# A change to a kernel

A Trainium2 kernel in raw Bass. Each change is traced through the code before it is run; then its result is given, and at the end why.

## The inputs

From the reference program:

~~~python
kernel_name = 'mk_gps_d1_gnn_r8_b8b90d'
~~~

The reference program's inputs, by name, type and shape:

~~~text
x: float32 [6250, 256]
src: int32 [206250]
dst: int32 [206250]
edge_weight: float32 [206250]
L0_gnn_W6: float32 [256, 256]
L0_gnn_b6: float32 [256]
L0_gnn_W7: float32 [256, 256]
L0_gnn_b7: float32 [256]
L0_gnn_Wp: float32 [256, 256]
L0_gnn_bp: float32 [256]
L0_mix_wq: float32 [256, 256]
L0_mix_wk: float32 [256, 256]
L0_mix_wv: float32 [256, 256]
L0_mix_wo: float32 [256, 256]
L0_mix_bo: float32 [256]
L0_mix_ln_k_g: float32 [64]
L0_mix_ln_k_b: float32 [64]
L0_mix_ln_v_g: float32 [64]
L0_mix_ln_v_b: float32 [64]
L0_ffn_Wr: float32 [256, 8]
L0_ffn_br: float32 [8]
L0_ffn_W1: float32 [8, 256, 512]
L0_ffn_b1: float32 [8, 512]
L0_ffn_W2: float32 [8, 512, 256]
L0_ffn_b2: float32 [8, 256]
L0_ffn_gamma: float32 [256]
L0_ffn_beta: float32 [256]
~~~

## The kernel

This version passes the check below. Parts that the changes do not touch are left out, as marked.

~~~python
import concourse.bass as bass
from concourse import mybir
from contextlib import ExitStack
N = 6250
D = 256
E = 206250
NE = 8
F = 512
CAPACITY = 977.0
P = 128
W = 32
QT = 4
R = 125
NT = N // R
HI = -(-N // P)
AW = max(HI * P, N + W)
# ... lines 17 to 23 stand in the diff
PD = 14
RT = 7
HR = NT * RT
ZB = 96
SL = 64
CR = 1000
SP_ = 2 * SL + P
RQ = 6
TW = 258
# ... lines 33 to 35 left out
CHUNKS = [(c, min(4, NT - c)) for c in range(0, NT, 4)]
NC = len(CHUNKS)
# ... lines 38 to 40 left out
DB = 8
NA = 5
GW = 16
RG = -(-T // GW)
RB = 2
# ... lines 46 to 52 stand in the diff
AP_ = NT * P
BATCHES = [(t, min(DB, T - t)) for t in range(0, T, DB)]
BUILD_AT = {}
for _d in range(ND):
    for _t in range(KT):
        BUILD_AT.setdefault(_d * PD + _t * PD // KT, []).append(_d * KT + _t)
MULT_AT = {}
for _d in range(ND):
# ... lines 61 to 98 stand in the diff
        s = max(s, ready_step((i + 1) * R))
        at[s] = i
# ... lines 101 to 113 left out
        at = ready_step((CHUNKS[c][0] + CHUNKS[c][1]) * R)
# ... lines 115 to 117 left out
    at = ready_step((CHUNKS[NC - 2][0] + CHUNKS[NC - 2][1]) * R)
    plan += [(at, [seg]) for seg in a[:4]]
    a = a[4:]
    at = ready_step(N)
# ... lines 122 to 124 left out
    for at, segs in plan:
# ... lines 126 to 129 left out
STREAM_AT = stream_steps()
STEPS1 = max(STREAM_AT) + 1
Y_STEPS = 3 * NT + 1
# ... lines 133 to 140 stand in the diff
fp32 = mybir.dt.float32
i32 = mybir.dt.int32
# ... lines 143 to 151 stand in the diff
def gnn_block(nc, srcT, srcR, dstT, dstR, dstO, wO, wT, x, W6, b6, W7, b7, Wp, bp, wkvT, woT, wq, bo, lng, lnb,
              Wr, br, W1, b1, W2, b2, gamma, beta, need, out):
    ctx = ExitStack()
    with ctx:
        def sb(name, shape, dt=fp32):
            return ctx.enter_context(nc.sbuf_tensor(name, shape, dt))
        def dram(name, shape, dt=fp32):
            return nc.dram_tensor(name, shape, dt, kind="Internal").ap()
        def sem(name):
            return ctx.enter_context(nc.semaphore(name))
        t1 = dram("t1", [N, TW])
# ... lines 163 to 171 left out
        src = sb("src", [P, T], i32)
        srcf = src[:, :].bitcast(fp32)
        rel = sb("rel", [P, T])
        wn = sb("wn", [P, T])
        accb = sb("accb", [P, 3 * (CR + SP_)])
        acc = accb[:, 0:2 * (CR + SP_)].rearrange("p (h n) -> p h n", h=2)
        degr = accb[0:1, 2 * (CR + SP_):3 * (CR + SP_)]
        xb = sb("xb", [P, NT * XC])
        X = xb[:, :].rearrange("p (t c) -> p t c", c=XC)
        ab = sb("ab", [P, 2 * AP_ + 8])
        A = [ab[0:R, k * AP_:(k + 1) * AP_].rearrange("p (h c) -> p h c", c=P) for k in range(2)]
        A1 = [ab[0:R, k * AP_ + 1:(k + 1) * AP_ + 1].rearrange("p (h c) -> p h c", c=P) for k in range(2)]
        ringb = sb("ringb", [P, RQ * QT * TW])
        msg = ringb[:, :].rearrange("p (s c) -> p s c", c=TW)
        Sb = sb("Sb", [P, 3, QT, W])
        Eq = sb("Eq", [P, 2, QT, W])
        wn4 = sb("wn4", [P, 2, QT])
        mbuf = sb("mbuf", [P, 2056])
# ... lines 190 to 196 stand in the diff
        Lb = mlb[:, 2 * MLS * HR:2 * MLS * (HR + R)].rearrange("p (s c) -> p s c", c=R)
        iof = sb("iof", [P, max(HR, P)])
        pidx = sb("pidx", [P, 1])
        ident = sb("ident", [P, P])
        fold = sb("fold", [P, W])
        ones = sb("ones", [P, P])
# ... lines 203 to 218 left out
        xt = kvb[:, 0:2 * D].rearrange("p (k d) -> p k d", d=D)
        xT = kvb[:, 2 * D:2 * D + 4 * R].rearrange("p (k h c) -> p k h c", k=2, h=2)
        kvs = kvb[:, 4 * D:6 * D]
# ... lines 222 to 226 left out
        mv = sb("mv", [P, 2, LNB, 2])
# ... lines 228 to 234 stand in the diff
        rt = sb("rt", [1, 16, NE])
        rti = rt[0:1, 13, 0:2].bitcast(i32)
# ... lines 237 to 250 left out
        dT = ringb[:, 0:T].bitcast(i32)
# ... lines 252 to 259 left out
        hot_hi = hotb[:, :, DB * R:DB * (R + NT)].rearrange("p r (j c) -> p r j c", j=DB)
# ... lines 261 to 275 stand in the diff
        dOx = dOf.bitcast(i32)
        wOx = mbuf[0:RG, 0:GW * P + 2]
# ... lines 278 to 286 left out
        bdt = ab[:, AP_:AP_ + D].rearrange("p (h c) -> p h c", h=2)
# ... lines 288 to 297 left out
        F2 = ring(ab, 2 * 8 * 4 * R, RF)
# ... lines 299 to 306 stand in the diff
            return ap[i * R:(i + 1) * R, 0:D]
# ... lines 308 to 314 stand in the diff
        s_dig, s_pc, s_st = (sem(k) for k in ("s_dig", "s_pc", "s_st"))
        s_hh, s_hl, s_wa, s_wp, s_dm = (sem(k) for k in ("s_hh", "s_hl", "s_wa", "s_wp", "s_dm"))
        s_nv, s_nsq, s_nx = (sem(k) for k in ("s_nv", "s_nsq", "s_nx"))
        s_qb, s_rel = sem("s_qb"), sem("s_rel")
        s_dcp, s_dsum, s_rsd, s_flag = (sem(k) for k in ("s_dcp", "s_dsum", "s_rsd", "s_flag"))
        s_g = [sem(f"s_g{i}") for i in range(RQ)]
        s_eq, s_S, s_mm, s_cp, s_tr, s_add, s_dad, s_pass = (
            sem(k) for k in ("s_eq", "s_S", "s_mm", "s_cp", "s_tr", "s_add", "s_dad", "s_pass"))
        s_xs, s_M, s_L, s_az, s_bld, s_ev, s_r0, s_mul, s_lc, s_tc = (
            sem(k) for k in ("s_xs", "s_M", "s_L", "s_az", "s_bld", "s_ev", "s_r0", "s_mul", "s_lc", "s_tc"))
# ... lines 325 to 329 left out
        l_t2 = [sem("l_t2_0"), sem("l_t2_1")]
        l_xr, l_w2, l_rdi, l_rb = (sem(k) for k in ("l_xr", "l_w2", "l_rdi", "l_rb"))
        l_ap = [sem(f"l_ap{k}") for k in range(5)]
        s_bd, s_mp, s_ma = sem("s_bd"), sem("s_mp"), sem("s_ma")
        l_yx, l_y = [sem("l_yx0"), sem("l_yx1")], [sem("l_y0"), sem("l_y1")]
        s_yad, s_ybo = sem("s_yad"), sem("s_ybo")
# ... lines 336 to 351 left out
        def loads_of(n, parity):
            return (n + 1 - parity) // 2
# ... lines 354 to 371 left out
        def slot_of(t):
            s = next(at for at, b in BUILD_AT.items() if t in b)
            return s % 2 * MLS + BUILD_AT[s].index(t)
        def r0_before(t):
            return t - -(-t // KT)
        def pe_program(e):
# ... lines 378 to 396 left out
            def kv(s):
                n = s - FIRST
                i, ph = divmod(n, 5)
# ... lines 400 to 408 stand in the diff
                if ph == 0:
                    e.wait_ge(l_kx[k], 16 * loads_of(i + 1, k))
# ... lines 411 to 424 left out
            def hidden(i, s, slowly):
# ... lines 426 to 430 left out
                if not slowly:
# ... lines 432 to 434 left out
                    e.matmul(PS[4][0:R, P - 2:P - 1], degr[:, c0:c0 + R], ones[0:1, 0:1], start=True, stop=True)
                for h in range(2):
# ... lines 437 to 472 stand in the diff
# ... lines 473 to 496 left out
            def sums(L, s):
# ... lines 498 to 501 left out
                if s in FIN_AT:
                    dense_turn(L, FIN_AT[s])
                for t in b[:1]:
# ... lines 505 to 512 stand in the diff
# ... lines 513 to 626 left out
            with e.If(flag != 0):
# ... lines 628 to 633 stand in the diff
# ... lines 634 to 684 left out
        def dve_program(e):
# ... lines 686 to 704 left out
            def norm_x(n):
                b, ph = divmod(n, 9)
                k = b % 2
                if n < 0 or b >= NB:
                    return
                if ph == 0:
                    e.wait_ge(l_x[k], 16 * loads_of(b + 1, k))
                    for t in range(LNB):
                        e.bn_stats(st[0:R, k, t, :], X[0:R, LNB * b + t, 0:D]).then_inc(s_nv, 1)
                if ph == 1:
                    e.wait_ge(s_nv, 13 * b + 5)
                    for t in range(LNB):
                        e.bn_aggr(mv[0:R, k, t, :], st[0:R, k, t, :]).then_inc(s_nv, 1)
                if ph == 3:
                    e.wait_ge(s_nsq, b + 1)
                    e.reciprocal(rs[0:R, k, :], rs[0:R, k, :]).then_inc(s_nv, 1)
                if ph == 4:
                    e.wait_ge(s_nv, 13 * b + 11)
                    e.tensor_tensor(mv[0:R, k, :, 0], mv[0:R, k, :, 0], rs[0:R, k, :], ALU.mult).then_inc(s_nv, 1)
# ... lines 724 to 736 stand in the diff
            tc = tq[:, 0:ND]
            def tile_bounds(n):
                if n == 0:
                    e.wait_ge(l_dR, 16)
# ... lines 741 to 759 stand in the diff
                    e.wait_ge(s_qb, 7)
                    e.scalar_tensor_tensor(rel[:, TS:T], hi_f[:, TS:T], float(RT), rel[:, TS:T], ALU.mult,
                                           ALU.add).then_inc(s_qb, 1)
                if n == 14:
                    e.wait_ge(s_qb, 8)
                    e.tensor_copy(srcf[:, TS:T], lo_f[:, TS:T]).then_inc(s_rel, 1)
# ... lines 766 to 779 stand in the diff
            def worst(k, ap):
                e.tensor_reduce(sv[0:1, k:k + 1], ap, AX.X, ALU.max).then_inc(s_st, 1)
            def checks(n):
# ... lines 783 to 786 left out
                if n == 21:
                    e.wait_ge(s_qb, 16)
                    worst(0, tq)
# ... lines 790 to 796 stand in the diff
                    worst(1, tq)
# ... lines 798 to 804 stand in the diff
                    worst(2, tq)
                    worst(9, tt2[:, 0:ND])
# ... lines 807 to 813 stand in the diff
                    worst(3, tc)
# ... lines 815 to 833 stand in the diff
# ... lines 834 to 836 left out
                e.tensor_tensor(hot_hi[:, r, 0:n, :], iof[:, 0:NT].unsqueeze(1).to_broadcast([P, n, NT]),
# ... lines 838 to 847 stand in the diff
# ... lines 848 to 921 left out
            def hidden(i, slowly):
# ... lines 923 to 935 left out
                e.memset(acc[:, :, c0:c0 + R], 0.0).then_inc(s_hz, 1)
                e.memset(degr[:, c0:c0 + R], 0.0).then_inc(s_hz, 1)
# ... lines 938 to 952 stand in the diff
                                rel[:, QT * j:QT * j + QT].unsqueeze(2).to_broadcast([P, QT, W]),
                                ALU.is_equal).then_inc(s_eq, 1)
            def weigh_S(L, j):
                qi, slot = L * NQ + j, j % RQ
                if L == 0:
                    e.wait_ge(s_g[slot], 64 * (j // RQ + 1))
                    e.tensor_tensor(wn4[:, j % 2, :], wn[:, QT * j:QT * j + QT], msg[:, slot * QT:slot * QT + QT, D + 1],
                                    ALU.mult).then_inc(s_eq, 1)
                    e.wait_ge(s_eq, 2 * j + 2)
                    by = wn4[:, j % 2, :]
                else:
                    e.wait_ge(s_eq, 2 * NQ + j + 1)
                    by = wn[:, QT * j:QT * j + QT]
                if qi >= 3:
                    e.wait_ge(s_mm, qi - 2)
                e.tensor_tensor(Sb[:, qi % 3, :, :], Eq[:, j % 2, :, :], by.unsqueeze(2).to_broadcast([P, QT, W]),
                                ALU.mult).then_inc(s_S, 1)
            def settled_window():
# ... lines 971 to 992 stand in the diff
                e.tensor_tensor(o, o, PS[3][:, 0:2 * P].rearrange("p (h c) -> p h c", h=2), ALU.add).then_inc(s_add, 1)
# ... lines 994 to 999 left out
            def hots(s):
                b = BUILD_AT.get(s)
                if not b:
                    return
                if builds_before(s - 1):
                    e.wait_ge(s_bld, builds_before(s - 1))
                n, o, c0 = len(b), s % 2 * MLS, TS + b[0]
                e.tensor_tensor(Mb[:, o:o + n, :], iof[:, 0:HR].unsqueeze(1).to_broadcast([P, n, HR]),
                                rel[:, c0:c0 + n].unsqueeze(2).to_broadcast([P, n, HR]), ALU.is_equal).then_inc(s_M, 1)
                for k in range(n):
                    e.tensor_scalar(Lb[:, o + k, :], iof[:, 0:R], srcf[:, c0 + k:c0 + k + 1], wn[:, c0 + k:c0 + k + 1],
                                    ALU.is_equal, ALU.mult).then_inc(s_L, 1)
            def first_column(t):
                d, k = divmod(t, KT)
                if k == 0:
                    if d >= 2:
# ... lines 1016 to 1029 stand in the diff
                e.sem_clear(w_v)
            def slow_tile(L, col, rows):
# ... lines 1032 to 1096 left out
            with e.If(flag != 0):
# ... lines 1098 to 1100 left out
                for s in range(STEPS0):
                    if s - 1 in HID_AT:
                        hidden(HID_AT[s - 1], True)
# ... lines 1104 to 1130 stand in the diff
            e.wait_ge(l_as[1], 16 * loads_of(ND, 1))
            e.memset(bdt[:, :, :], 0.0).then_inc(s_bd, 1)
# ... lines 1133 to 1139 stand in the diff
            e.wait_ge(s_bd, 6)
            def side_y(n):
# ... lines 1142 to 1144 left out
                    return
# ... lines 1146 to 1151 stand in the diff
            def stream(c, seg, slowly):
# ... lines 1153 to 1203 left out
            with e.If(flag != 0):
                slow_sums(1)
                e.tensor_copy(slow[:, 9:10], iof[:, 0:1]).then_inc(s_pass, 1)
                for s in range(STEPS1):
                    side_y(s - FIRST)
# ... lines 1209 to 1224 stand in the diff
                e.tensor_copy(slow[:, 9:10], iof[:, 0:1]).then_inc(s_pass, 1)
            done = [0]
# ... lines 1227 to 1316 left out
        def act_program(e):
            e.wait_ge(l_w, 16)
            e.wait_ge(s_const, 8)
            def norm_x(n):
                b, ph = divmod(n, 9)
                k = b % 2
                if n < 0 or b >= NB:
                    return
                if ph == 1:
                    e.wait_ge(s_nv, 13 * b + 10)
                    e.activation(rs[0:R, k, :], mv[0:R, k, :, 1], ACT.Sqrt, bias=eps5[0:R, :]).then_inc(s_nsq, 1)
                for t in {6: (0, 1), 7: (2, 3), 8: (4,)}.get(ph, ()):
                    if t == 0:
                        e.wait_ge(s_nv, 13 * b + 13)
                    row = X[0:R, LNB * b + t, 0:D]
                    e.activation(row, row, ACT.Identity, bias=mv[0:R, k, t, 0:1], scale=rs[0:R, k, t:t + 1]).then_inc(s_nx, 1)
            for c, (t0, n) in enumerate(BATCHES):
                r = c % RD
                e.wait_ge(s_hh, c + 1)
# ... lines 1336 to 1342 stand in the diff
            e.wait_ge(s_flag, 1)
            flag = e.value_load(flg[0:1, 0:1], min_val=0, max_val=1)
# ... lines 1345 to 1366 left out
            def hidden(i, slowly):
                row = hid[0:R, i % 2, :]
                e.wait_ge(s_hadd, i + 1)
                if slowly:
# ... lines 1371 to 1382 stand in the diff
                if L * ND + d >= 1:
                    e.wait_ge(s_tc, L * ND + d)
                e.activation(agd[:, 0:wd], PS[3][:, 0:wd], ACT.Copy).then_inc(s_lc, 1)
# ... lines 1386 to 1407 stand in the diff
# ... lines 1408 to 1429 left out
            with e.If(flag != 0):
# ... lines 1431 to 1438 left out
                for s in range(STEPS0):
                    if s - 1 in HID_AT:
                        hidden(HID_AT[s - 1], True)
# ... lines 1442 to 1449 stand in the diff
# ... lines 1450 to 1490 left out
            with e.If(flag != 0):
# ... lines 1492 to 1494 left out
                for s in range(STEPS1):
                    side_y(s - FIRST)
                    for c, seg in STREAM_AT.get(s, ()):
# ... lines 1498 to 1505 stand in the diff
                    if s + 1 in FIN_AT:
                        lift_chunk(1, FIN_AT[s + 1])
# ... lines 1508 to 1523 left out
        def pool_program(e):
# ... lines 1525 to 1535 left out
            def neighbours(n):
                m, a_ = divmod(n, 4)
                if n < 0 or m > 3:
                    return
                o, w_ = 512 * a_, 512 + (m in (0, 3) and a_ == 3)
                if n == 0:
                    e.wait_ge(s_dig, 9)
                    e.wait_ge(s_qb, 2)
                if a_ == 0 and m:
                    e.wait_ge(s_pc, n)
                if m == 0:
                    e.tensor_tensor(diff[:, o:o + w_], dOf[:, o + 1:o + w_ + 1], dOf[:, o:o + w_], ALU.subtract).then_inc(s_pc, 1)
                if m == 1:
                    e.tensor_tensor(prod[:, o:o + w_], diff[:, o:o + w_], diff[:, o + 1:o + w_ + 1], ALU.mult).then_inc(s_pc, 1)
                if m == 2:
                    e.tensor_tensor(psq[:, o:o + w_], prod[:, o:o + w_], prod[:, o:o + w_], ALU.mult).then_inc(s_pc, 1)
                if m == 3:
                    e.tensor_tensor(pair[:, o:o + w_], wOx[:, o:o + w_], wOx[:, o + 1:o + w_ + 1], ALU.add).then_inc(s_pc, 1)
            for c, (t0, n) in enumerate(BATCHES):
                if n > NA:
                    e.wait_ge(s_hh, c + 1)
# ... lines 1557 to 1565 stand in the diff
            e.wait_ge(s_dm, len(BATCHES))
# ... lines 1567 to 1589 left out
        def sp_program(e):
            e.dma_start(src[:, :], srcT).then_inc(l_src, 16)
            e.dma_start(wn[:, :], wT).then_inc(l_w, 16)
            for b in range(2):
# ... lines 1594 to 1602 stand in the diff
            e.dma_start(LNG, lng.rearrange("a d -> (a d)").partition_broadcast(P)).then_inc(l_wts, 16)
            e.dma_start(LNB_, lnb.rearrange("a d -> (a d)").partition_broadcast(P)).then_inc(l_wts, 16)
# ... lines 1605 to 1649 left out
            for s in range(STEPS0):
# ... lines 1651 to 1655 left out
                if s - 1 in HID_AT:
                    i = HID_AT[s - 1]
                    e.wait_ge(s_hrl, i + 1)
                    e.dma_start(tile_rows(t2, i), hid[0:R, i % 2, :]).then_inc(l_t2[i % 2], 16)
# ... lines 1660 to 1665 stand in the diff
                e.dma_start(X[0:R, NT // 5 * p:NT // 5 * (p + 1), 0:D],
                            t2[N // 5 * p:N // 5 * (p + 1), :].rearrange("(t p) d -> p t d", p=R)).then_inc(l_xr, 16)
# ... lines 1668 to 1671 left out
# ... lines 1672 to 1688 stand in the diff
# ... lines 1689 to 1830 left out
~~~

## The check

Each version is built for the chip and then run in the instruction-level simulator with its race detector on. The run must end, and the outputs must be finite and agree with the reference within bounds. A version can fail by a data race, a semaphore race, a deadlock, NaN or inf, wrong values, a read of memory that it has not written, or a refusal by the build. The simulator fills memory that was never written with NaN and refuses most reads of bytes that still belong to an earlier tile.

## Change 1, to the kernel above

~~~diff
--- before.py
+++ after.py
@@ -17,7 +17,11 @@
 TR = -(-E // P)
 ND = 18
 KT = 30
-NQ = -(-(TR - KT * ND) // QT)
+GR = 6
+GT = GR * QT
+NG = -(-(TR - KT * ND) // GT)
+NQ = NG * GR
+NR = NG * QT
 T = KT * ND + QT * NQ
 TS = QT * NQ
 TD = KT * ND
@@ -46,7 +50,6 @@
 CW = 4 * D
 RF = 3
 FIRST = 6
-NG = 10
 MLS = 3
 HK = R + 2 * NT
 XC = D + 1
@@ -61,38 +64,44 @@
     for _k in range(NT):
         MULT_AT.setdefault((_d + 1) * PD + _k * PD // NT, []).append((_d, _k))
 FIN_AT = {(d + 2) * PD: d for d in range(ND)}
-JD = [(d + 2) * PD - 3 for d in range(ND)]
-assert JD[-1] <= NQ and max(len(b) for b in BUILD_AT.values()) <= MLS
+JD = [((d + 2) * PD - 3) // GR for d in range(ND)]
+assert JD[-1] <= NG and max(len(b) for b in BUILD_AT.values()) <= MLS
 ORDER = []
-for _j in range(NQ + 1):
+for _j in range(NG + 1):
     ORDER += [("c", d) for d in range(ND) if JD[d] == _j]
-    if _j < NQ:
-        ORDER.append(("q", _j))
+    if _j < NG:
+        ORDER.append(("g", _j))
 FIRST_TILE = {}
 _t = 0
 for _u in ORDER:
     FIRST_TILE[_u] = _t
-    _t += QT if _u[0] == "q" else KT
+    _t += GT if _u[0] == "g" else KT
 assert _t == T
-UNITS = [("q", j) for j in range(NQ)] + [("c", d) for d in range(ND)]
-COLUMNS = [FIRST_TILE[u] + k for u in UNITS for k in range(QT if u[0] == "q" else KT)]
-LO_MIN = {u: int(FIRST_TILE[u] * P * N / E) - SL for u in UNITS}
-LO_MAX = {u: LO_MIN[u] + 2 * SL for u in UNITS}
-ORIGIN = {u: max(LO_MIN[u], 0) // CR * CR for u in UNITS}
-LAST = max(NQ - 1, max(FIN_AT))
+for _g in range(NG):
+    for _j in range(QT):
+        FIRST_TILE["r", QT * _g + _j] = FIRST_TILE["g", _g] + GR * _j
+COLUMNS = [FIRST_TILE["r", QT * g + j] + r for g in range(NG) for r in range(GR) for j in range(QT)]
+COLUMNS += [FIRST_TILE["c", d] + k for d in range(ND) for k in range(KT)]
+PARTS = [("r", j) for j in range(NR)] + [("c", d) for d in range(ND)]
+LO_MIN = {u: int(FIRST_TILE[u] * P * N / E) - SL for u in PARTS}
+LO_MAX = {u: LO_MIN[u] + 2 * SL for u in PARTS}
+ORIGIN = {u: max(LO_MIN[u], 0) // CR * CR for u in PARTS}
+ADD_AT = {(g + 1) * GR + 1: g for g in range(NG)}
+LAST = max(max(ADD_AT), max(FIN_AT))
 ADDED = []
 for _s in range(LAST + 1):
     if _s in FIN_AT:
         ADDED.append((_s, ("c", FIN_AT[_s])))
-    if _s < NQ:
-        ADDED.append((_s, ("q", _s)))
+    if _s in ADD_AT:
+        ADDED += [(_s, ("r", QT * ADD_AT[_s] + j)) for j in range(QT)]
 ADD_NO = {u: k for k, (_, u) in enumerate(ADDED)}
 ADD_STEP = {u: s for s, u in ADDED}
 NU = len(ADDED)
+assert NU == len(PARTS)
 def adds_before(s):
     return sum(1 for at, _ in ADDED if at < s)
 def ready_step(rows):
-    return 1 + max(ADD_STEP[u] for u in UNITS if LO_MIN[u] < rows)
+    return 1 + max(ADD_STEP[u] for u in PARTS if LO_MIN[u] < rows)
 def hidden_steps():
     at, s = {}, 0
     for i in range(NT):
@@ -133,8 +142,8 @@
 assert FIRST + Y_STEPS <= STEPS1
 _freed = {i: s for s, i in HID_AT.items()}
 _freed1 = {c: s for s, segs in STREAM_AT.items() for c, k in segs if k == "relu1"}
-for _u in UNITS:
-    _low = min(LO_MAX[_u] + (W if _u[0] == "q" else P), N) - CR
+for _u in PARTS:
+    _low = min(LO_MAX[_u] + (W if _u[0] == "r" else P), N) - CR
     assert LO_MAX[_u] + P - ORIGIN[_u] <= CR + SP_
     assert all(_freed[i] < ADD_STEP[_u] for i in range(NT) if i * R < _low), _u
     assert all(_freed1[c] < ADD_STEP[_u] for c in range(NC) if CHUNKS[c][0] * R < _low), _u
@@ -143,9 +152,9 @@
 ALU = mybir.AluOpType
 ACT = mybir.ActivationFunctionType
 AX = mybir.AxisListType
-N_NEED = 3 * (NQ + ND) + 16
+N_NEED = 3 * (NR + ND) + 16
 def limits():
-    rows = [[f(u) for u in UNITS] for f in (LO_MIN.get, LO_MAX.get, ORIGIN.get)]
+    rows = [[f(u) for u in PARTS] for f in (LO_MIN.get, LO_MAX.get, ORIGIN.get)]
     return rows[0] + rows[1] + rows[2] + [
         W - 0.5, 0.5, 0.5, 0.5, 0.5, RT - 0.5, 0.5, RT - 0.5, P - RT + 0.5, 0.5 - (ZB - RT), 0.5, -1e-4, 0.0, -1e-20,
         1e15, 0.0]
@@ -190,7 +199,7 @@
         hid = mbuf[:, 0:2 * D].rearrange("p (k d) -> p k d", d=D)
         yo = mbuf[:, 2 * D:4 * D].rearrange("p (k d) -> p k d", d=D)
         msb = mbuf[:, 4 * D:6 * D].rearrange("p (k d) -> p k d", d=D)
-        ag = mbuf[:, 6 * D:6 * D + 2 * XC].rearrange("p (k c) -> p k c", c=XC)
+        ag = mbuf[:, 6 * D:6 * D + XC]
         agd = sb("agd", [P, XC])
         mlb = sb("mlb", [P, 2 * MLS * (HR + R)])
         Mb = mlb[:, 0:2 * MLS * HR].rearrange("p (s c) -> p s c", c=HR)
@@ -228,7 +237,7 @@
         rs = sb("rs", [P, 2, LNB])
         cs = sb("cs", [P, 2, NC])
         csum = rdi_[:, NT + 2:NT + 4]
-        tbq = sb("tbq", [1, NQ], i32)
+        tbq = sb("tbq", [1, NR], i32)
         tbc = sb("tbc", [1, ND], i32)
         tbt = sb("tbt", [1, TD], i32)
         flg = sb("flg", [1, 1], i32)
@@ -261,15 +270,15 @@
         hot_w = hotb[:, :, DB * (R + NT):DB * HK].rearrange("p r (j c) -> p r j c", j=DB)
         mins = ab[:, HOT:HOT + RG * GW]
         maxs = ab[0:1, HOT + RG * GW:HOT + 2 * RG * GW]
-        U = NQ + ND
+        U = NR + ND
         lomin, lomax, org, thr = (need_[:, k:k + n] for k, n in ((0, U), (U, U), (2 * U, U), (3 * U, 16)))
-        qlo = mlb[:, 0:NQ]
-        clo = mlb[:, NQ:NQ + ND]
-        qhi = mlb[0:1, U:U + NQ]
-        tq = mlb[0:1, U + NQ:U + 2 * NQ]
-        tt = mlb[0:1, U + 2 * NQ:U + 2 * NQ + TD]
-        tt2 = mlb[0:1, U + 2 * NQ + TD:U + 2 * NQ + 2 * TD]
-        TQ_ = U + 2 * NQ + 2 * TD
+        qlo = mlb[:, 0:NR]
+        clo = mlb[:, NR:NR + ND]
+        qhi = mlb[0:1, U:U + NR]
+        tq = mlb[0:1, U + NR:U + 2 * NR]
+        tt = mlb[0:1, U + 2 * NR:U + 2 * NR + TD]
+        tt2 = mlb[0:1, U + 2 * NR + TD:U + 2 * NR + 2 * TD]
+        TQ_ = U + 2 * NR + 2 * TD
         assert TQ_ + R <= 2 * MLS * (HR + R)
         dsum = mlb[:, TQ_:TQ_ + R]
         dOf = kvb[0:RG, 0:GW * P + 2]
@@ -299,8 +308,7 @@
         GAM, BET, b2bc = (ringb[:, k * D:(k + 1) * D] for k in range(3))
         b2r = ringb[0:1, 3 * D:5 * D].rearrange("p (k d) -> p k d", k=2)
         PS = [ctx.enter_context(nc.psum_tensor(f"ps{i}", [P, 512], fp32)) for i in range(8)]
-        psb = PS[2][0:R, 0:HR].rearrange("p (h r) -> p h r", r=RT)
-        TURN = 320
+        psb = [PS[k][0:R, 0:HR].rearrange("p (h r) -> p h r", r=RT) for k in (2, 7)]
         def rows_of(ap, c):
             return ap[CHUNKS[c][0] * R:(CHUNKS[c][0] + CHUNKS[c][1]) * R, :].rearrange("(t p) d -> p t d", p=R)
         def tile_rows(ap, i):
@@ -308,7 +316,7 @@
         def blocks(ap):
             return ap[:, 0:D].rearrange("(b t p) d -> b p t d", t=LNB, p=R)
         s_const = sem("s_const")
-        l_src, l_w, l_dR, l_ins, l_wts = (sem("l_" + k) for k in ("src", "w", "dR", "ins", "wts"))
+        l_src, l_w, l_dR, l_ins, l_nb, l_wts = (sem("l_" + k) for k in ("src", "w", "dR", "ins", "nb", "wts"))
         N_WTS = 8
         l_x = [sem("l_x0"), sem("l_x1")]
         l_t1, l_red, l_bnd, l_dego = (sem(k) for k in ("l_t1", "l_red", "l_bnd", "l_dego"))
@@ -400,9 +408,11 @@
                 k = i % 2
                 if ph == 0 and 1 <= i <= NT:
                     e.wait_ge(s_kv, 8 * i)
+                    if i == 1:
+                        e.matmul(PS[6][:, 0:2 * P], ones[0:1, :], degr[:, CR:CR + 2 * P], start=True, stop=False)
                     for h in range(2):
-                        ins = e.matmul(PS[6 + h][:, 0:P], kvs[0:R, D + h * P:D + (h + 1) * P],
-                                       kvs[0:R, h * P:(h + 1) * P], start=i == 1, stop=i == NT)
+                        ins = e.matmul(PS[6][:, h * P:(h + 1) * P], kvs[0:R, D + h * P:D + (h + 1) * P],
+                                       kvs[0:R, h * P:(h + 1) * P], start=False, stop=i == NT and h == 1)
                     ins.then_inc(s_kk, 1)
                 if n < 0 or i >= NT:
                     return
@@ -437,36 +447,37 @@
                     lhs = accs[:, h, i * R:(i + 1) * R] if slowly else acc[:, h, c0:c0 + R]
                     ins = e.matmul(PS[4][0:R, D:2 * D], lhs, w6[:, h, :], start=h == 0, stop=h == 1)
                 ins.then_inc(s_hmm, 1)
-            def turn(L, j):
-                e.wait_ge(s_cp, L * NQ + j + 1)
-                bank = PS[j % 2]
+            def turn(L, g):
+                e.wait_ge(s_cp, L * NG + g + 1)
+                bank = PS[g % 2]
                 if L == 0:
-                    e.matmul(bank[0:1, TURN + 2 * W:TURN + 3 * W], ag[:, j % 2, D:D + 1], fold[:, :], start=True, stop=True)
+                    e.matmul(bank[0:1, 2 * P:3 * P], ag[:, D:D + 1], ident[:, :], start=True, stop=True)
                 for h in range(2):
-                    ins = e.matmul(bank[:, TURN + h * W:TURN + (h + 1) * W], ag[:, j % 2, h * P:(h + 1) * P],
-                                   fold[:, :], start=True, stop=True)
+                    ins = e.transpose(bank[:, h * P:(h + 1) * P], ag[:, h * P:(h + 1) * P], ident[:, :])
                 ins.then_inc(s_tr, 1)
             def mm(L, j):
                 qi, slot, wd = L * NQ + j, j % RQ, (XC if L == 0 else D)
+                g, r = divmod(j, GR)
                 e.wait_ge(s_g[slot], 64 * (L * len(range(slot, NQ, RQ)) + j // RQ + 1))
                 e.wait_ge(s_S, qi + 1)
-                if j >= 2:
-                    e.wait_ge(s_add, L * NU + ADD_NO["q", j - 2] + 1)
+                if r == 0 and g >= 2:
+                    done = ADD_NO["r", QT * (g - 2) + QT - 1] + 1
+                    e.wait_ge(s_add, L * NU + done)
                     if L == 0:
-                        e.wait_ge(s_dad, ADD_NO["q", j - 2] + 1)
+                        e.wait_ge(s_dad, done)
                 for k in range(QT):
-                    ins = e.matmul(PS[j % 2][k * W:(k + 1) * W, 0:wd], Sb[:, qi % 3, k, :], msg[:, slot * QT + k, 0:wd],
-                                   start=True, stop=True)
+                    ins = e.matmul(PS[g % 2][k * W:(k + 1) * W, 0:wd], Sb[:, qi % 3, k, :], msg[:, slot * QT + k, 0:wd],
+                                   start=r == 0, stop=r == GR - 1)
                 ins.then_inc(s_mm, 1)
             def build(t):
                 s = next(at for at, b in BUILD_AT.items() if t in b)
                 e.wait_ge(s_M, batches_before(s) + 1)
                 e.wait_ge(s_L, t + 1)
-                if t >= 1:
-                    e.wait_ge(s_ev, t)
-                    if r0_before(t):
-                        e.wait_ge(s_r0, r0_before(t))
-                e.matmul(PS[2][0:R, 0:HR], Lb[:, slot_of(t), :], Mb[:, slot_of(t), :],
+                if t >= 2:
+                    e.wait_ge(s_ev, t - 1)
+                    if r0_before(t - 1):
+                        e.wait_ge(s_r0, r0_before(t - 1))
+                e.matmul(PS[(2, 7)[t % 2]][0:R, 0:HR], Lb[:, slot_of(t), :], Mb[:, slot_of(t), :],
                          start=True, stop=True).then_inc(s_bld, 1)
             def dense(L, d, k):
                 wd = XC if L == 0 else D
@@ -505,8 +516,8 @@
                     build(t)
                 for d, k in m[:2]:
                     dense(L, d, k)
-                if s < NQ:
-                    turn(L, s)
+                if s in ADD_AT:
+                    turn(L, ADD_AT[s])
                 for t in b[1:2]:
                     build(t)
                 for d, k in m[2:]:
@@ -628,6 +639,8 @@
                 slow_sums(1)
                 e.wait_ge(s_pass, 2)
                 e.sem_inc(s_mul, 5 * ND)
+                for k in range(5):
+                    e.wait_ge(l_ap[k], 16 * ND)
                 for s in range(STEPS1):
                     side_y(s - FIRST)
                     for c, seg in STREAM_AT.get(s, ()):
@@ -724,13 +737,14 @@
                 if ph == 5:
                     e.wait_ge(s_nv, 13 * b + 12)
                     e.tensor_scalar(mv[0:R, k, :, 0], mv[0:R, k, :, 0], -1.0, None, ALU.mult).then_inc(s_nv, 1)
-            by4 = mins[:, 0:TS].rearrange("p (q j) -> p q j", j=QT)
+            by_run = mins[:, 0:TS].rearrange("p (g r j) -> p g j r", r=GR, j=QT)
             mind = mins[:, TS:T]
             by30 = mind.rearrange("p (d k) -> p d k", k=KT)
             maxd = maxs[:, TS:T]
             max30 = maxd.rearrange("p (d k) -> p d k", k=KT)
-            rel4 = rel[:, 0:TS].rearrange("p (q j) -> p q j", j=QT)
-            dT4 = dT[:, 0:TS].rearrange("p (q j) -> p q j", j=QT)
+            rel4 = rel[:, 0:TS].rearrange("p (g r j) -> p g r j", r=GR, j=QT)
+            dT4 = dT[:, 0:TS].rearrange("p (g r j) -> p g r j", r=GR, j=QT)
+            qlo3 = qlo.rearrange("p (g j) -> p g j", j=QT)
             tt30 = tt.rearrange("p (d k) -> p d k", k=KT)
             tt29 = tt2[:, 0:ND * (KT - 1)]
             tt29v = tt29.rearrange("p (d k) -> p d k", k=KT - 1)
@@ -741,19 +755,20 @@
                     e.tensor_reduce(red[:, 0, :], dR3, AX.X, ALU.min).then_inc(s_qb, 1)
                 if n == 1:
                     e.tensor_reduce(red[:, 1, :], dR3, AX.X, ALU.max).then_inc(s_qb, 1)
-                if n == 2:
-                    e.wait_ge(l_ins, 16 * 4)
+                if n == 24:
+                    e.wait_ge(l_nb, 16 * 2)
                     e.tensor_copy(dOf, dOx).then_inc(s_dig, 1)
                 if n == 9:
                     e.wait_ge(l_bnd, 32)
-                    e.tensor_reduce(qlo, by4, AX.X, ALU.min).then_inc(s_qb, 1)
+                    e.tensor_reduce(qlo3, by_run, AX.X, ALU.min).then_inc(s_qb, 1)
                 if n == 10:
-                    e.tensor_reduce(qhi, maxs[:, 0:TS].rearrange("p (q j) -> p q j", j=QT), AX.X, ALU.max).then_inc(s_qb, 1)
+                    e.tensor_reduce(qhi.rearrange("p (g j) -> p g j", j=QT),
+                                    maxs[:, 0:TS].rearrange("p (g r j) -> p g j r", r=GR, j=QT), AX.X, ALU.max).then_inc(s_qb, 1)
                     e.tensor_reduce(clo, by30, AX.X, ALU.min).then_inc(s_qb, 1)
                 if n == 11:
                     e.wait_ge(s_qb, 5)
-                    e.wait_ge(l_ins, 16 * 4)
-                    e.tensor_tensor(rel4, dT4, qlo.unsqueeze(2).to_broadcast([P, NQ, QT]), ALU.subtract).then_inc(s_qb, 1)
+                    e.wait_ge(l_ins, 16 * 2)
+                    e.tensor_tensor(rel4, dT4, qlo3.unsqueeze(2).to_broadcast([P, NG, GR, QT]), ALU.subtract).then_inc(s_qb, 1)
                 if n == 12:
                     e.tensor_tensor(rel[:, TS:T], dT[:, TS:T], mind, ALU.subtract).then_inc(s_qb, 1)
                 if n == 13:
@@ -766,14 +781,14 @@
                 if n == 15:
                     e.tensor_tensor(tt30, by30[0:1, :, :], clo[0:1, :].unsqueeze(2).to_broadcast([1, ND, KT]),
                                     ALU.subtract).then_inc(s_qb, 1)
-                    e.tensor_tensor(tq, qlo[0:1, :], org[:, 0:NQ], ALU.subtract).then_inc(s_qb, 1)
+                    e.tensor_tensor(tq, qlo[0:1, :], org[:, 0:NR], ALU.subtract).then_inc(s_qb, 1)
                 if n == 16:
                     e.wait_ge(s_qb, 10)
                     e.tensor_copy(tbt[:, :], tt).then_inc(s_qb, 1)
                     e.tensor_copy(tbq[:, :], tq).then_inc(s_qb, 1)
                 if n == 17:
                     e.wait_ge(s_qb, 12)
-                    e.tensor_tensor(tc, clo[0:1, :], org[:, NQ:U], ALU.subtract).then_inc(s_qb, 1)
+                    e.tensor_tensor(tc, clo[0:1, :], org[:, NR:U], ALU.subtract).then_inc(s_qb, 1)
                 if n == 18:
                     e.wait_ge(s_qb, 13)
                     e.tensor_copy(tbc[:, :], tc).then_inc(s_qb, 1)
@@ -790,7 +805,7 @@
                     worst(6, tt29)
                 if n == 22:
                     e.wait_ge(s_st, 4)
-                    e.tensor_tensor(tq, lomin[:, 0:NQ], qlo[0:1, :], ALU.subtract).then_inc(s_qb, 1)
+                    e.tensor_tensor(tq, lomin[:, 0:NR], qlo[0:1, :], ALU.subtract).then_inc(s_qb, 1)
                     e.tensor_tensor(tt29v, by30[0:1, :, 1:KT], by30[0:1, :, 0:KT - 1], ALU.subtract).then_inc(s_qb, 1)
                 if n == 23:
                     e.wait_ge(s_qb, 18)
@@ -798,7 +813,7 @@
                     worst(7, tt29)
                 if n == 24:
                     e.wait_ge(s_st, 6)
-                    e.tensor_tensor(tq, qlo[0:1, :], lomax[:, 0:NQ], ALU.subtract).then_inc(s_qb, 1)
+                    e.tensor_tensor(tq, qlo[0:1, :], lomax[:, 0:NR], ALU.subtract).then_inc(s_qb, 1)
                     e.tensor_scalar(tt2[:, 0:ND], tt30[:, :, KT - 1], -1.0, None, ALU.mult).then_inc(s_qb, 1)
                 if n == 25:
                     e.wait_ge(s_qb, 20)
@@ -807,7 +822,7 @@
                     worst(8, tt30[:, :, KT - 1])
                 if n == 26:
                     e.wait_ge(s_st, 9)
-                    e.tensor_tensor(tc, lomin[:, NQ:U], clo[0:1, :], ALU.subtract).then_inc(s_qb, 1)
+                    e.tensor_tensor(tc, lomin[:, NR:U], clo[0:1, :], ALU.subtract).then_inc(s_qb, 1)
                     e.tensor_tensor(tt, maxd, mind[0:1, :], ALU.subtract).then_inc(s_qb, 1)
                 if n == 27:
                     e.wait_ge(s_qb, 22)
@@ -815,19 +830,19 @@
                     worst(5, tt)
                 if n == 28:
                     e.wait_ge(s_st, 11)
-                    e.tensor_tensor(tc, clo[0:1, :], lomax[:, NQ:U], ALU.subtract).then_inc(s_qb, 1)
+                    e.tensor_tensor(tc, clo[0:1, :], lomax[:, NR:U], ALU.subtract).then_inc(s_qb, 1)
                 if n == 29:
                     e.wait_ge(s_qb, 23)
                     worst(4, tc)
-                if n == 110:
+                if n == 126:
                     e.wait_ge(s_pc, 12)
                     e.tensor_reduce(fl[0:RG, 0:1], psq, AX.X, ALU.max).then_inc(s_st, 1)
-                if n == 116:
+                if n == 132:
                     e.wait_ge(s_pc, 16)
                     e.tensor_reduce(fl[0:RG, 1:2], pair, AX.X, ALU.min).then_inc(s_st, 1)
-                if n == 122:
+                if n == 133:
                     e.tensor_reduce(fl[0:RG, 2:3], wOx, AX.X, ALU.min).then_inc(s_st, 1)
-                if n == 123:
+                if n == 134:
                     e.wait_ge(s_st, 15)
                     e.tensor_scalar(fl[0:RG, 1:3], fl[0:RG, 1:3], -1.0, None, ALU.mult).then_inc(s_st, 1)
             for c, (t0, n) in enumerate(BATCHES):
@@ -838,10 +853,10 @@
                                 hi_f[:, t0:t0 + n].unsqueeze(2).to_broadcast([P, n, NT]), ALU.is_equal).then_inc(s_hh, 1)
                 e.tensor_tensor(hot_lo[:, r, 0:n, :], iof[:, 0:R].unsqueeze(1).to_broadcast([P, n, R]),
                                 lo_f[:, t0:t0 + n].unsqueeze(2).to_broadcast([P, n, R]), ALU.is_equal).then_inc(s_hl, 1)
-                norm_x(c - 2)
-                tile_bounds(c - 8)
-                checks(c - 8)
-            for n in range(len(BATCHES) - 8, 124):
+                norm_x(c - 10)
+                tile_bounds(c - 14)
+                checks(c - 14)
+            for n in range(len(BATCHES) - 14, 135):
                 tile_bounds(n)
                 checks(n)
             e.wait_ge(s_dm, len(BATCHES))
@@ -938,15 +953,14 @@
                 freed[0] += 2
             regs = {}
             def columns_of(kind, table, n, group, width):
-                g, k = divmod(n, group)
-                if k == 0:
+                if n % group == 0:
                     m = min(group, table.shape[1] - n)
                     for j in range(m):
-                        if (kind, g % 2, j) not in regs:
-                            regs[kind, g % 2, j] = e.alloc_register(f"{kind}{g % 2}_{j}")
-                    e.reg_load([regs[kind, g % 2, j] for j in range(m)], table[0:1, n:n + m])
+                        if (kind, j) not in regs:
+                            regs[kind, j] = e.alloc_register(f"{kind}_{j}")
+                    e.reg_load([regs[kind, j] for j in range(m)], table[0:1, n:n + m])
                     for j in range(m):
-                        regs[kind, g * group + j, "at"] = e.snap(regs[kind, g % 2, j], min_val=0, max_val=width)
+                        regs[kind, n + j, "at"] = e.snap(regs[kind, j], min_val=0, max_val=width)
                 return regs[kind, n, "at"]
             def equal(L, j):
                 e.tensor_tensor(Eq[:, j % 2, :, :], iof[:, 0:W].unsqueeze(1).to_broadcast([P, QT, W]),
@@ -971,22 +985,23 @@
                 if added[0]:
                     e.wait_ge(s_add, added[0])
                 e.wait_ge(s_hz, freed[0])
-            def add(L, j):
-                b = columns_of(f"q{L}_", tbq, j, 8, CR + SP_ - W)
-                settled_window()
-                e.wait_ge(s_tr, L * NQ + j + 1)
-                o = acc[:, :, bass.ds(b, W)]
-                bank = PS[j % 2]
-                e.tensor_tensor(o, o, bank[:, TURN:TURN + 2 * W].rearrange("p (h c) -> p h c", h=2),
-                                ALU.add).then_inc(s_add, 1)
-                if L == 0:
-                    if added[0]:
-                        e.wait_ge(s_dad, added[0])
-                    o = degr[:, bass.ds(b, W)]
-                    e.tensor_tensor(o, o, bank[0:1, TURN + 2 * W:TURN + 3 * W], ALU.add).then_inc(s_dad, 1)
-                added[0] += 1
+            def add(L, g):
+                bank = PS[g % 2]
+                for j in range(QT):
+                    b = columns_of(f"q{L}", tbq, QT * g + j, 16, CR + SP_ - W)
+                    settled_window()
+                    e.wait_ge(s_tr, L * NG + g + 1)
+                    o = acc[:, :, bass.ds(b, W)]
+                    e.tensor_tensor(o, o, bank[:, 0:2 * P].rearrange("p (h c) -> p h c", h=2)[:, :, j * W:(j + 1) * W],
+                                    ALU.add).then_inc(s_add, 1)
+                    if L == 0:
+                        if added[0]:
+                            e.wait_ge(s_dad, added[0])
+                        o = degr[:, bass.ds(b, W)]
+                        e.tensor_tensor(o, o, bank[0:1, 2 * P + j * W:2 * P + (j + 1) * W], ALU.add).then_inc(s_dad, 1)
+                    added[0] += 1
             def add_chunk(L, d):
-                b = columns_of(f"c{L}_", tbc, d, 2, CR + SP_ - P)
+                b = columns_of(f"c{L}", tbc, d, 6, CR + SP_ - P)
                 settled_window()
                 e.wait_ge(s_tc, L * ND + d + 1)
                 o = acc[:, :, bass.ds(b, P)]
@@ -1016,14 +1031,14 @@
                         e.wait_ge(s_mul, 5 * (d - 1))
                         e.wait_ge(l_as[d % 2], 16 * loads_of(d - 1, d % 2))
                     e.memset(A[d % 2][:, :, ZB:P], 0.0).then_inc(s_az, 1)
-                    columns_of("t", tbt, t, 10, P - RT)
+                    columns_of("t", tbt, t, KT, P - RT)
                     return
-                b = columns_of("t", tbt, t, 10, P - RT)
+                b = columns_of("t", tbt, t, KT, P - RT)
                 e.wait_ge(s_ev, t + 1)
                 if r0_before(t):
                     e.wait_ge(s_r0, r0_before(t))
                 o = A[d % 2][:, :, bass.ds(b, 1)]
-                e.tensor_tensor(o, o, psb[:, :, 0:1], ALU.add).then_inc(s_r0, 1)
+                e.tensor_tensor(o, o, psb[t % 2][:, :, 0:1], ALU.add).then_inc(s_r0, 1)
             def settle(ins):
                 ins.then_inc(w_v, 1)
                 e.wait_ge(w_v, 1)
@@ -1104,27 +1119,30 @@
                     kv(s)
             with e.Else():
                 hots(0)
-                equal(0, 0)
-                weigh_S(0, 0)
+                for j in range(2):
+                    equal(0, j)
+                    weigh_S(0, j)
                 for s in range(STEPS0):
                     b = BUILD_AT.get(s, [])
+                    if s + 2 < NQ:
+                        equal(0, s + 2)
+                        weigh_S(0, s + 2)
                     if s in HID_AT and HID_AT[s] and HID_AT[s] % 8 == 0:
                         merge()
-                    hots(s + 1)
                     if s in FIN_AT:
                         add_chunk(0, FIN_AT[s])
                     for t in b[:1]:
                         first_column(t)
-                    if s < NQ:
-                        add(0, s)
-                    for t in b[1:]:
+                    if s in ADD_AT:
+                        add(0, ADD_AT[s])
+                    for t in b[1:2]:
                         first_column(t)
+                    hots(s + 1)
                     if s - 1 in HID_AT:
                         hidden(HID_AT[s - 1], False)
+                    for t in b[2:]:
+                        first_column(t)
                     kv(s)
-                    if s + 1 < NQ:
-                        equal(0, s + 1)
-                        weigh_S(0, s + 1)
                 e.tensor_copy(slow[:, 8:9], iof[:, 0:1]).then_inc(s_pass, 1)
             e.wait_ge(s_kk, NT)
             e.wait_ge(s_mul, 5 * ND)
@@ -1133,7 +1151,7 @@
             e.wait_ge(s_bd, 1)
             for h in range(2):
                 for o in (0, 64):
-                    e.tensor_scalar(bdt[o:o + 64, h, o:o + 64], PS[6 + h][o:o + 64, o:o + 64], 1.0 / N, None,
+                    e.tensor_scalar(bdt[o:o + 64, h, o:o + 64], PS[6][o:o + 64, h * P + o:h * P + o + 64], 1.0 / N, None,
                                     ALU.mult).then_inc(s_bd, 1)
             e.wait_ge(l_w2, 16 * 6)
             e.tensor_tensor(BOP, bo_b, bp_b, ALU.add).then_inc(s_bd, 1)
@@ -1146,6 +1164,8 @@
                 e.wait_ge(s_kmm, NT + i + 1)
                 if i >= 2:
                     e.wait_ge(l_y[k], 16 * loads_of(i - 1, k))
+                else:
+                    e.wait_ge(l_t2[k], 16 * loads_of(NT, k))
                 e.tensor_tensor(hid[0:R, k, :], PS[5][0:R, 0:D], yo[0:R, k, :], ALU.add).then_inc(s_yad, 1)
                 e.wait_ge(s_yad, i + 1)
                 e.tensor_tensor(hid[0:R, k, :], hid[0:R, k, :], BOP[0:R, :], ALU.add).then_inc(s_ybo, 1)
@@ -1209,16 +1229,17 @@
                     for c, seg in STREAM_AT.get(s, ()):
                         stream(c, seg, True)
             with e.Else():
-                equal(1, 0)
-                weigh_S(1, 0)
+                for j in range(2):
+                    equal(1, j)
+                    weigh_S(1, j)
                 for s in range(STEPS1):
+                    if s + 2 < NQ:
+                        equal(1, s + 2)
+                        weigh_S(1, s + 2)
                     if s in FIN_AT:
                         add_chunk(1, FIN_AT[s])
-                    if s < NQ:
-                        add(1, s)
-                    if s + 1 < NQ:
-                        equal(1, s + 1)
-                        weigh_S(1, s + 1)
+                    if s in ADD_AT:
+                        add(1, ADD_AT[s])
                     side_y(s - FIRST)
                     for c, seg in STREAM_AT.get(s, ()):
                         stream(c, seg, False)
@@ -1336,7 +1357,7 @@
                 for j in range(min(NA, n)):
                     e.activation(hot_w[:, r, j, :], hot_hi[:, r, j, :], ACT.Copy,
                                  scale=wn[:, t0 + j:t0 + j + 1]).then_inc(s_wa, 1)
-                norm_x(c - 2)
+                norm_x(c - 10)
             e.wait_ge(s_rsd, 1)
             e.activation(scl[0:R, :, 1], scl[0:R, :, 0], ACT.Sqrt).then_inc(s_nsq, 1)
             e.wait_ge(l_wts, 16 * N_WTS)
@@ -1371,12 +1392,12 @@
                     e.activation(row, row, ACT.Relu).then_inc(s_hrl, 1)
                 else:
                     e.activation(row, row, ACT.Relu, scale=scl[0:R, i, 1:2]).then_inc(s_hrl, 1)
-            def lift(L, j):
-                qi, wd = L * NQ + j, (XC if L == 0 else D)
-                e.wait_ge(s_mm, qi + 1)
-                if qi >= 2:
-                    e.wait_ge(s_tr, qi - 1)
-                e.activation(ag[:, j % 2, 0:wd], PS[j % 2][:, 0:wd], ACT.Copy).then_inc(s_cp, 1)
+            def lift(L, g):
+                wd = XC if L == 0 else D
+                e.wait_ge(s_mm, L * NQ + GR * (g + 1))
+                if L * NG + g >= 1:
+                    e.wait_ge(s_tr, L * NG + g)
+                e.activation(ag[:, 0:wd], PS[g % 2][:, 0:wd], ACT.Copy).then_inc(s_cp, 1)
             def lift_chunk(L, d):
                 wd = XC if L == 0 else D
                 e.wait_ge(s_mul, 5 * (L * ND + d + 1))
@@ -1386,22 +1407,22 @@
             regs = {}
             def evict(t):
                 d, k = divmod(t, KT)
-                g, m = divmod(t, 10)
-                if m == 0:
-                    w_ = min(10, TD - t)
-                    for j in range(w_):
-                        if (g % 2, j) not in regs:
-                            regs[g % 2, j] = e.alloc_register(f"a{g % 2}_{j}")
-                    e.reg_load([regs[g % 2, j] for j in range(w_)], tbt[0:1, t:t + w_])
-                    for j in range(w_):
-                        regs["at", t + j] = e.snap(regs[g % 2, j], min_val=0, max_val=P - RT)
+                if k == 0:
+                    for j in range(KT):
+                        if j not in regs:
+                            regs[j] = e.alloc_register(f"a_{j}")
+                    e.reg_load([regs[j] for j in range(KT)], tbt[0:1, t:t + KT])
+                    for j in range(KT):
+                        regs["at", t + j] = e.snap(regs[j], min_val=0, max_val=P - RT)
                 b = regs["at", t]
                 e.wait_ge(s_bld, t + 1)
+                if t >= 1:
+                    e.wait_ge(s_ev, t)
                 if k == 0:
                     e.wait_ge(s_az, d + 1)
-                    e.activation(A[d % 2][:, :, bass.ds(b, RT)], psb, ACT.Copy).then_inc(s_ev, 1)
+                    e.activation(A[d % 2][:, :, bass.ds(b, RT)], psb[t % 2], ACT.Copy).then_inc(s_ev, 1)
                 else:
-                    e.activation(A1[d % 2][:, :, bass.ds(b, RT - 1)], psb[:, :, 1:RT], ACT.Copy).then_inc(s_ev, 1)
+                    e.activation(A1[d % 2][:, :, bass.ds(b, RT - 1)], psb[t % 2][:, :, 1:RT], ACT.Copy).then_inc(s_ev, 1)
             def scale_rows(s):
                 for t in range(4 * s, min(4 * s + 4, NT)):
                     if t == 0:
@@ -1442,8 +1463,8 @@
                     kv(s)
             with e.Else():
                 for s in range(STEPS0):
-                    if s < NQ:
-                        lift(0, s)
+                    if s + 1 in ADD_AT:
+                        lift(0, ADD_AT[s + 1])
                     for t in BUILD_AT.get(s, ()):
                         evict(t)
                     scale_rows(s)
@@ -1498,8 +1519,8 @@
                         stream(c, seg)
             with e.Else():
                 for s in range(STEPS1):
-                    if s < NQ:
-                        lift(1, s)
+                    if s + 1 in ADD_AT:
+                        lift(1, ADD_AT[s + 1])
                     side_y(s - FIRST)
                     for c, seg in STREAM_AT.get(s, ()):
                         stream(c, seg)
@@ -1557,9 +1578,9 @@
                     e.tensor_tensor(hot_w[:, c % RD, NA:n, :], hot_hi[:, c % RD, NA:n, :],
                                     wn[:, t0 + NA:t0 + n].unsqueeze(2).to_broadcast([P, n - NA, NT]),
                                     ALU.mult).then_inc(s_wp, 1)
-                if c % 6 == 0:
-                    neighbours(c // 6 - 2)
-            for n in range(max((len(BATCHES) - 1) // 6 - 1, 0), 16):
+                if c % 5 == 0:
+                    neighbours(c // 5 - 8)
+            for n in range(max((len(BATCHES) - 1) // 5 - 7, 0), 16):
                 neighbours(n)
             e.wait_ge(l_t1, 16 * NB)
             e.wait_ge(s_rel, 1)
@@ -1594,9 +1615,9 @@
                 e.dma_start(X[0:R, LNB * b:LNB * b + LNB, 0:D], blocks(x)[b]).then_inc(l_x[b], 16)
             e.dma_start(dR3, dstR.rearrange("g (q e) -> g q e", e=P)).then_inc(l_dR, 16)
             e.dma_start(dT, dstT).then_inc(l_ins, 16)
-            e.dma_start(dOx, dstO).then_inc(l_ins, 16)
-            e.dma_start(wOx, wO).then_inc(l_ins, 16)
             e.dma_start(need_, need).then_inc(l_ins, 16)
+            e.dma_start(dOx, dstO).then_inc(l_nb, 16)
+            e.dma_start(wOx, wO).then_inc(l_nb, 16)
             for to, fr in ((w6, W6), (wkv, wkvT), (wr, Wr)):
                 e.dma_start(to[:, :, :], fr.rearrange("(h p) n -> p h n", p=P)).then_inc(l_wts, 16)
             e.dma_start(B6[:, :], b6.rearrange("a d -> (a d)").partition_broadcast(P)).then_inc(l_wts, 16)
@@ -1660,6 +1681,12 @@
                 if s == LATE_AT:
                     load_late_weights()
             e.dma_start(rsd_in.rearrange("(t p) -> p t", p=R), rdi[0:R, :], allow_slow_non_contiguous=True).then_inc(l_rdi, 16)
+            def y_load(i):
+                k = i % 2
+                e.dma_start(xt[0:R, k, :], tile_rows(t1, i)).then_inc(l_yx[k], 16)
+                e.dma_start(yo[0:R, k, :], tile_rows(x, i)).then_inc(l_yx[k], 16)
+            y_load(0)
+            y_load(1)
             for k in range(2):
                 e.wait_ge(l_t2[k], 16 * loads_of(NT, k))
             for p in range(5):
@@ -1672,17 +1699,12 @@
             root_load(0)
             def side_y(n):
                 i, ph = divmod(n, 3)
-                if n < 0 or ph:
-                    return
-                if 1 <= i <= NT:
+                if ph == 0 and 1 <= i <= NT:
                     e.wait_ge(s_ybo, i)
                     e.dma_start(tile_rows(y0, i - 1), hid[0:R, (i - 1) % 2, :]).then_inc(l_y[(i - 1) % 2], 16)
-                if i < NT:
-                    k = i % 2
-                    if i >= 2:
-                        e.wait_ge(s_yad, i - 1)
-                    e.dma_start(xt[0:R, k, :], tile_rows(t1, i)).then_inc(l_yx[k], 16)
-                    e.dma_start(yo[0:R, k, :], tile_rows(x, i)).then_inc(l_yx[k], 16)
+                if ph == 1 and 1 <= i < NT - 1:
+                    e.wait_ge(s_yad, i)
+                    y_load(i + 1)
             def stream(c, seg):
                 (i0, n), k = CHUNKS[c], c % 2
                 j, ci = half(c)
~~~

### Trace

1. The hunks in order.
- Constants: GR=6, GT=24; the old `NG = 10` goes. TR=1612, so 1072 tiles give NG=45, NQ=270, NR=180, T=1620, TS=1080.
- ORDER, COLUMNS, PARTS, ADD_AT, ADDED: four runs of six tiles per group.
- `ag` becomes one buffer. `tbq`, `qlo`, `tq`, `need_` take NR.
- `psb`: PS[2] and PS[7]. New semaphore `l_nb`.
- PE: kk sums both go in PS[6], seeded from `degr[:, CR:CR+2P]`; `turn` per group; `mm` accumulates; `build` alternates banks; slow branch waits `l_ap`.
- DVE: bounds by run, shifted setup steps, single register sets, four-window `add`, S built two steps ahead, `hots` later, `bdt` from PS[6], an `l_t2` wait.
- ACT: `lift` per group, `evict` alternates. Pool: neighbours moved. SP: loads split and y loads earlier.

2. Layout. Do host columns, `rel` and matmuls agree? COLUMNS runs g, r, j with tile `FIRST_TILE["r", QT*g+j] + r`. Quartet q=6g+r, member j is column 24g+4r+j. `by_run` reads `(g r j) -> p g j r` and reduces r, so qlo[4g+j] is the minimum of the run. `qlo3.unsqueeze(2)` broadcasts along r against `(g r j)`. `mm` writes member k to partitions 32k and keeps them for r=0..5. They agree. The free patterns have three dims, which `s3s3d3_tt` holds.

3. Window width. Six tiles hold 768 edges at 33 per row, about 23.3 rows on average, below W=32. The last group starts at tile 1596; its last run starts at 1614, row 6260, LO_MIN 6196, LO_MAX 6324. A pad destination near 6249 fits, but host padding is left out. `TQ_`=198+360+1080=1638, plus 125, is at most 2850. `maxs` ends 32 columns later than before; HOT is left out.

4. PSUM group. For g=0, r=0 each of four matmuls has start=True on its own quadrant of PS[0]. The Trainium skill's PSUM page gives the zero region as bank × written quadrants, so none clears another's bits. r=1..5 add. g=1 uses PS[1]. g=2 (j=12) waits for `ADD_NO["r", 3] + 1` in both `s_add` and `s_dad`, after the last read of PS[0]. g=44 ends at j=269, on PS[0]. Layer 1 g=0 also uses PS[0] without an add wait. Its gather reads t2, which needs all hidden tiles and hence all layer-0 adds; the gather's own lines are left out, but `ready_step` places the last tile after ADD_STEP 271.

5. Lift and turn. ADD_AT is 7, 13, ..., 271. ACT lifts g at step 6(g+1), waiting `s_mm` for L*270+6(g+1), one increment per quartet. The single `ag` is protected by `s_tr >= L*NG+g`. `turn` waits `s_cp` L*45+g+1, then overwrites columns 0:256, already copied out (and, in layer 0, 256:384 for the degree row). Row j*32+w becomes column j*32+w, which `add` slices. The degree matmul is ag column^T × ident, a [1,128] row. Its start flag and the transposes' flags clear only bits, and nothing accumulates afterwards until r=0 starts afresh. Layer 1 g=0 waits `s_tr` 45, which layer 0 delivers.

6. Adds. Overlapping windows of the four runs are serialised by `settled_window` on `s_add` and by the `s_dad` wait. ADDED puts a chunk before runs in a shared step, as DVE does. NU=198. LAST=271. The build's window assertions need rows about 900 behind to be freed; the add lag is about 6 steps of 23 rows plus SL, so they have room.

7. S two steps ahead. Could `weigh_S(s+2)` wait for a PE matmul that waits on DVE? At step s it waits `s_mm >= s`, so mm(s-1). That needs S(s-1), made at step s-3. Earlier PE builds need at most `hots(s-2)`, made in step s-3, and r0 of two tiles back, in steps at most s-1. The add two groups back is long done. No cycle. Eq and wn4 alternate as before; Sb has three slots and mm(s-1) frees slot (s+2)%3. In layer 1, step 1 waits 271, which is mm(1,0). It closes.

8. Step order on DVE. `add` at step 7 waits for a turn that PE issues after `build(b[0])`; DVE has already done or needs only r0 of earlier tiles. `hots(s+1)` waits for builds before step s, all issuable. A third tile's build needs r0 of b[0] only, done before `hidden`. No cycle here.

9. Two build banks. build(t) waits `s_ev >= t-1` and r0 through t-2: PS[2] or PS[7] is free. Now evict(t+1) may overlap first_column(t). The first writes columns b'+1..b'+6, the second column b, and sorted destinations give b' >= b, so the bytes are disjoint. Does evict(t+1) destroy tile t's data? Tile t reaches at most column b', so only zeros beyond are replaced. Column b' gets its add after `s_ev >= t+2`. Evict against evict is held by `s_ev >= t`. Every t=30d copies into the other A buffer after `s_az`. Other users of PS[7] are in left-out lines.

10. The kk seed. At i=1, s=11, the matmul writes ones × `degr[:, 1000:1256]` with start=True to 256 columns of PS[6]; later matmuls have start=False and add. Is that slice zero? Adds by step 11 lie at rows below about 500, and a spill near 1000 comes near a sixth of the run. The initial memset is left out; DVE adds already need it in `settled_window`, and PE has waited for `s_kv` 8. Without the seed, h=1's start would clear h=0's bits; with it neither is lost. `bdt` reads `h*P+o`, the matching block.

11. Registers. `columns_of` reloads one set only when n is a group multiple, and all snapped values of the former group have been used: t by 30, q by 16, c by 6. About 52 are needed at once on DVE, 30 on ACT. By name DVE allocates 32+12+30=74. Whether lifetimes are shared is builder behaviour not shown; this stays a risk of refusal.

12. Setup shift. There are 203 batches, the last with n=4. DVE n=24 falls at c=38 and raises `s_dig` after `l_nb` 32; Pool's first neighbour is at c=40. Pool's n=15 is at c=115, DVE's `s_pc` 16 wait at c=146. n=134 is c=148, inside the loop; the tail ranges are empty. `dT` and `need_` still have two loads, `l_ins` 32, waited at n=11 before `org` is used. `wOx` is covered through `s_dig` 9. `s_st` counts 12, 13, 14, 15 as before. `norm_x` moved equally on DVE and ACT.

13. Early y loads. xt was last read by PE around step 256; SP passed the last `s_hrl` wait, downstream of later PE matmuls, which complete in order. yo shares no bytes with hid. Later, y_load(i+1) waits `s_yad` i, so yo of i-1, same parity, was read, and that followed its kmm. Loads 2..49 come from i=1..48. DVE writes hid for i=0,1 only after `l_t2[k]`, closing the overwrite while t2 is stored.

14. Slow branch. `l_ap[k]` waits 16*18; SP's loads are left out, so its count cannot be checked. The check's data should take the fast path by step 3.

15. Weighing. No fault follows from the printed lines. The riskiest new access is evict(t+1) beside first_column(t), closed by sorted columns with `A1` starting one past b'; evict against evict is closed by `e.wait_ge(s_ev, t)`. Remaining doubts are the register count, the removed constant `NG = 10` in unseen lines, and unseen users of PS[7]. The forecast is that the version should pass.

Verdict before the run: it passes the check (chance of passing: 75 in 100).

### Result

The version passed the check. It also gave the right result on a Trainium2 chip.

## Why change 1 passed

A near version failed with a data race:

~~~text
RaceCondition: Single-core race (core 0)
WRITE(ab) without proper synchronization with prior op WRITE(ab) which is Activation instruction #1076, but this WRITE is only synchronized with Activation instructions through #1075.
Prior Instruction I-41045 : ACT Activation out=[dt.float32@ab_set:R[Activation_tmp_41043][[12808, 125], [128, 50], [1, 7]]] in=[dt.float32@ps2_set:[[512, 125], [1, 350]], 0, 1, 0] func=ActivationFunctionType.Copy  update:S[s_ev]++1
Current Instruction I-41053 : ACT Activation out=[dt.float32@ab_set:R[Activation_tmp_41051][[12808, 125], [128, 50], [1, 6]]] in=[dt.float32@ps7_set+1:[[512, 125], [7, 50], [1, 6]], 0, 1, 0] func=ActivationFunctionType.Copy  update:S[s_ev]++1
~~~

From that version to this one:

~~~diff
--- before.py
+++ after.py
@@ -409,7 +409,9 @@
                 if ph == 0 and 1 <= i <= NT:
                     e.wait_ge(s_kv, 8 * i)
+                    if i == 1:
+                        e.matmul(PS[6][:, 0:2 * P], ones[0:1, :], degr[:, CR:CR + 2 * P], start=True, stop=False)
                     for h in range(2):
                         ins = e.matmul(PS[6][:, h * P:(h + 1) * P], kvs[0:R, D + h * P:D + (h + 1) * P],
-                                       kvs[0:R, h * P:(h + 1) * P], start=i == 1 and h == 0, stop=i == NT)
+                                       kvs[0:R, h * P:(h + 1) * P], start=False, stop=i == NT and h == 1)
                     ins.then_inc(s_kk, 1)
                 if n < 0 or i >= NT:
@@ -1415,4 +1417,6 @@
                 b = regs["at", t]
                 e.wait_ge(s_bld, t + 1)
+                if t >= 1:
+                    e.wait_ge(s_ev, t)
                 if k == 0:
                     e.wait_ge(s_az, d + 1)
~~~

The change gives dense builds two banks. Before it, `build(t)` waited `e.wait_ge(s_ev, t)`, so `evict`'s `e.wait_ge(s_bld, t + 1)` also proved that every earlier copy had finished. Now `build(t)` waits only `e.wait_ge(s_ev, t - 1)`, and `s_bld` no longer covers evict(t-1).

Both evicts write the same A buffer. The prior op copies seven columns from `ps2`, which is the k == 0 branch at t = 30d. The current op copies six columns from `ps7_set+1`, which is k == 1 at t = 30d+1. Its build proves `s_ev >= 30d`, so only evicts up to tile 30d-1. The message says the same: synchronized through #1075, while the prior write is #1076. Columns b..b+6 and b'+1..b'+6 can meet.

`if t >= 1: e.wait_ge(s_ev, t)` restores the lost order. Evict(t) starts only when evicts 0..t-1 have incremented `s_ev`. ACT makes those increments itself, earlier in its program, so the wait adds no cycle. The other hunk, the seed matmul into PS[6], touches neither `ab` nor `s_ev` and has no part in this race; whether it was needed to pass is not shown.

The deciding rule comes from the message: the checker wants synchronization, such as a semaphore wait, between two overlapping writes of ACT. The Trainium skill's ScalarE page says back-to-back ACTIVATEs overlap by about 93 ns. It does not say whether their writes can land out of order; the near version on a chip is not run.

The trace in hindsight. The forecast was right. Step 9 decided it: it found the two-bank `build`, named `e.wait_ge(s_ev, t)` as what holds evict against evict, and step 15 kept that line among its reasons. One sentence of step 10 is too strong: without the seed, h=1 would clear h=0's bits only if it kept `start=i == 1`. The near version has no seed and sets start at h == 0 alone; by the Trainium skill's PSUM page h=1 then finds its bits clear and overwrites, so nothing is lost. The forecast did not rest on this. Recounted: NG 45, NQ 270, NR 180, T 1620, NU 198, 203 batches, 74 register names. The pass settles that the 74 register names fit, that no unseen line needs `NG = 10`, and that other uses of PS[7] do not clash in the run. Steps 3, 4, 10 and 14 leaned on left-out lines: host padding and `HOT`, the layer-1 gather, the memset of `degr`, and SP's `l_ap` loads. The slow branch of step 14 is likely not exercised.

To carry over. When one PSUM bank becomes two, recount what the producer's semaphore still proves about earlier consumers. If the consumers write overlapping SBUF bytes, the old single-bank wait may have been their only order, and they then need another, such as a wait on their own completion count.
